# Attention phase: moving the row-max writes into the query operand from the sync queue to the GpSimd queue

A Trainium2 kernel in raw Bass, reviewed for correctness before it was run.

## The reference

~~~python
import numpy as np
import jax
import jax.numpy as jnp
def _softmax(x, axis=-1):
    return jax.nn.softmax(x, axis=axis)
def _gelu(x):
    return jax.nn.gelu(x, approximate=True)
def _silu(x):
    return jax.nn.silu(x)
def _sigmoid(x):
    return jax.nn.sigmoid(x)
def _layernorm(x, axis=-1, eps=1e-05):
    m = jnp.mean(x, axis=axis, keepdims=True)
    v = jnp.var(x, axis=axis, keepdims=True)
    return (x - m) / jnp.sqrt(v + eps)
def _scatter_add(tgt, idx, src, axis=0):
    return tgt.at[idx].add(src)
def _segment_sum(src, seg, n):
    return jax.ops.segment_sum(src, seg, n)
kernel_name = 'mk_macaron_d1_jaxref_r8_068b1b'
def setup_inputs(seed: int=0):
    np.random.seed(seed)
    _w = jnp.asarray
    def _L0_attn_setup():
        import jax, jax.numpy as jnp
        import numpy as np
        HEADS = 16
        PHI = (1.0 + np.sqrt(5.0)) / 2.0
        def phi_bias(L):
            pos = jnp.arange(L, dtype=jnp.float32) * PHI % 1.0
            dist = jnp.abs(pos[:, None] - pos[None, :])
            return jnp.log(jnp.exp(-dist) + 1e-08)
        key = jax.random.key(seed)
        k1, k2, k3, k4 = jax.random.split(key, 4)
        B, L, D = (2, 256, 128)
        x = jax.random.normal(k1, (B, L, D), dtype=jnp.float32)
        w_qkv = jax.random.normal(k2, (D, 3 * D), dtype=jnp.float32) * D ** (-0.5)
        w_proj = jax.random.normal(k3, (D, D), dtype=jnp.float32) * D ** (-0.5)
        b_proj = jax.random.normal(k4, (D,), dtype=jnp.float32) * 0.01
        return {'x': x, 'w_qkv': w_qkv, 'w_proj': w_proj, 'b_proj': b_proj}
    _L0_attn_in = _L0_attn_setup()
    def _L0_ffn_setup():
        import jax, jax.numpy as jnp
        import numpy as np
        DIM = 128
        HIDDEN = 512
        E = 8
        B, S = (2, 512)
        key = jax.random.key(seed)
        ks = jax.random.split(key, 8)
        sd = 1.0 / np.sqrt(DIM)
        sh = 1.0 / np.sqrt(HIDDEN)
        return {'x': jax.random.normal(ks[0], (B, S, DIM), dtype=jnp.float32), 'router_w': jax.random.uniform(ks[1], (DIM, E), jnp.float32, -sd, sd), 'router_b': jax.random.uniform(ks[2], (E,), jnp.float32, -sd, sd), 'w1': jax.random.uniform(ks[3], (E, DIM, 2 * HIDDEN), jnp.float32, -sd, sd), 'b1': jax.random.uniform(ks[4], (E, 2 * HIDDEN), jnp.float32, -sd, sd), 'w2': jax.random.uniform(ks[5], (E, HIDDEN, DIM), jnp.float32, -sh, sh), 'b2': jax.random.uniform(ks[6], (E, DIM), jnp.float32, -sh, sh)}
    _L0_ffn_in = _L0_ffn_setup()
    _d = {'L0_attn_x': _L0_attn_in['x'], 'L0_attn_w_qkv': _L0_attn_in['w_qkv'], 'L0_attn_w_proj': _L0_attn_in['w_proj'], 'L0_attn_b_proj': _L0_attn_in['b_proj'], 'L0_ffn_router_w': _L0_ffn_in['router_w'], 'L0_ffn_router_b': _L0_ffn_in['router_b'], 'L0_ffn_w1': _L0_ffn_in['w1'], 'L0_ffn_b1': _L0_ffn_in['b1'], 'L0_ffn_w2': _L0_ffn_in['w2'], 'L0_ffn_b2': _L0_ffn_in['b2']}
    _x0 = _d['L0_attn_x']
    _d['L0_attn_x'] = jax.random.normal(jax.random.fold_in(jax.random.key(seed), 1), (4, 1024, 128), dtype=_x0.dtype)
    del _x0
    return _d
def reference(L0_attn_x, L0_attn_w_qkv, L0_attn_w_proj, L0_attn_b_proj, L0_ffn_router_w, L0_ffn_router_b, L0_ffn_w1, L0_ffn_b1, L0_ffn_w2, L0_ffn_b2):
    def _L0_attn_ref(x, w_qkv, w_proj, b_proj):
        import jax, jax.numpy as jnp
        import numpy as np
        HEADS = 16
        PHI = (1.0 + np.sqrt(5.0)) / 2.0
        def phi_bias(L):
            pos = jnp.arange(L, dtype=jnp.float32) * PHI % 1.0
            dist = jnp.abs(pos[:, None] - pos[None, :])
            return jnp.log(jnp.exp(-dist) + 1e-08)
        B, L, D = x.shape
        H = HEADS
        Dh = D // H
        scale = Dh ** (-0.5)
        qkv = (x @ w_qkv).reshape(B, L, 3, H, Dh)
        q = jnp.transpose(qkv[:, :, 0], (0, 2, 1, 3))
        k = jnp.transpose(qkv[:, :, 1], (0, 2, 1, 3))
        v = jnp.transpose(qkv[:, :, 2], (0, 2, 1, 3))
        attn = jnp.einsum('bhid,bhjd->bhij', q, k) * scale
        attn = attn + phi_bias(L)[None, None]
        attn = jax.nn.softmax(attn, axis=-1)
        out = jnp.einsum('bhij,bhjd->bhid', attn, v)
        out = jnp.transpose(out, (0, 2, 1, 3)).reshape(B, L, D)
        return out @ w_proj + b_proj
    def _L0_ffn_ref(x, router_w, router_b, w1, b1, w2, b2):
        import jax, jax.numpy as jnp
        import numpy as np
        DIM = 128
        HIDDEN = 512
        E = 8
        B, S = (2, 512)
        logits = jnp.einsum('bsd,de->bse', x, router_w) + router_b
        probs = jax.nn.softmax(logits, axis=-1)
        top1 = jnp.argmax(probs, axis=-1)
        out = jnp.zeros_like(x)
        for i in range(E):
            h = jnp.einsum('bsd,df->bsf', x, w1[i]) + b1[i]
            a, g = jnp.split(h, 2, axis=-1)
            y = jnp.einsum('bsh,hd->bsd', a * jax.nn.sigmoid(g), w2[i]) + b2[i]
            out = out + jnp.where((top1 == i)[..., None], y, 0.0)
        return out
    x = L0_attn_x
    x = x + 0.5 * _L0_ffn_ref(_layernorm(x, axis=-1), L0_ffn_router_w, L0_ffn_router_b, L0_ffn_w1, L0_ffn_b1, L0_ffn_w2, L0_ffn_b2)
    x = x + _L0_attn_ref(_layernorm(x, axis=-1), L0_attn_w_qkv, L0_attn_w_proj, L0_attn_b_proj)
    x = x + 0.5 * _L0_ffn_ref(_layernorm(x, axis=-1), L0_ffn_router_w, L0_ffn_router_b, L0_ffn_w1, L0_ffn_b1, L0_ffn_w2, L0_ffn_b2)
    return x
_drawn_inputs = setup_inputs
def setup_inputs(seed=0):
    import zlib
    import numpy as np
    out = dict(_drawn_inputs(seed))
    spreads = {}
    factors = {'L0_attn_b_proj': 3.85, 'L0_ffn_b1': 3.219}
    for name, (base, spread) in spreads.items():
        noise = np.random.default_rng([zlib.crc32(name.encode()), seed]).standard_normal(out[name].shape)
        drawn = base * np.exp(spread * noise) if base else spread * noise
        out[name] = jnp.asarray(drawn.astype(out[name].dtype))
    for name, factor in factors.items():
        out[name] = (out[name] * factor).astype(out[name].dtype)
    return out
~~~

## The kernel before

This version passed the check below.

Parts that the change does not touch are left out, as marked.

~~~python
from contextlib import ExitStack
import concourse.bass as bass
from concourse import mybir
P = 128
D = 128
B, L = 4, 1024
NTOK = B * L
NT = NTOK // P
HEADS, DH = 16, 8
NHEAD = B * HEADS
E, HID = 8, 512
ET = NT + E - 1
REGION = NTOK + P
SPARE = E - 1
ROW = {"a": D + 1, "b": 2 * D + 1}
W1 = 2 * HID + 2 * HID // P
KT = L // P
HALF = 512
VW = DH + 1
COMBO = 9 * DH
BIAS0, BIASN = COMBO, 6 * KT
MAX0 = BIAS0 + BIASN
TROWS = MAX0 + 2
QSEQ, KSEQ = "hhhml", "hmlhm"
STORES = len(QSEQ) + len(KSEQ)
QPART = 2
SROWS = 4 * DH
ROWSIZE = DH * 2 * L
HEADSIZE = len(KSEQ) * ROWSIZE
PBLK = L + P
XBUF = 4
NBUF = 4
LN_EPS = 1e-5
ALU = mybir.AluOpType
ACT = mybir.ActivationFunctionType
AX = mybir.AxisListType
# ... lines 37 to 39 left out
C_ID, C_TRI, C_ONE, C_IOTA, C_BASE, C_CARRY, C_TOK, C_TILE = 0, 128, 256, 384, 392, 400, 440, 472
C_DIAG = C_TILE + ET
C_END = C_DIAG + KT * P
class Mem:
    def __init__(self, nc, ctx):
        self.nc, self.ctx = nc, ctx
    def sb(self, name, shape, dt=F32):
        return self.ctx.enter_context(self.nc.sbuf_tensor(name, shape, dt))
    def ps(self, name, shape, dt=F32):
        return self.ctx.enter_context(self.nc.psum_tensor(name, shape, dt))
    def sem(self, name):
        return self.ctx.enter_context(self.nc.semaphore(name))
def scatter_group(nc, pool, d, g, xn, n):
    row = ROW[g.turn]
    for t in range(4 * n, 4 * n + 4):
        pool.indirect_dma_start(
            out=d.sorted[g.turn], out_offset=bass.IndirectOffsetOnAxis(ap=g.pos[:, t:t + 1], axis=0),
            in_=xn[:, t * row:(t + 1) * row], in_offset=None).then_inc(g.s_put, 16)
# ... lines 58 to 107 left out
def phase_tokens(nc, d, g, tag):
    groups = NT // 4
    first, attend, last_part = tag == "first", tag == "attend", tag == "last"
    with ExitStack() as ctx:
# ... lines 112 to 164 left out
        def _(sp):
# ... lines 166 to 193 left out
            if attend:
                load_results(sp, d, yb, s_src)
                for n in range(NBUF):
                    sp.dma_start(g.qop[n][BIAS0:MAX0, :], d.qbias).then_inc(g.s_init, 16)
                    sp.dma_start(g.kop[n][BIAS0:TROWS, :], d.kbias).then_inc(g.s_init, 16)
                for n in range(groups):
                    b, c = half(n)
# ... lines 201 to 216 left out
        @block.gpsimd
        def _(pool):
            def both_parities(n):
                b, c = half(n)
                pool.wait_ge(s_num_in[b], 64)
                nc.gpsimd.tensor_tensor(num[:, b % 2, 0, c], num[:, b % 2, 0, c], num[:, b % 2, 1, c],
                                        ALU.add).then_inc(s_num, 1)
            for t in range(-4, groups):
                if last_part and live(t + 4):
                    both_parities(t + 4)
                if attend and live(t + 4):
                    pool.wait_ge(s_src[t + 4], 16)
                    x = g.x[:, cols(t + 4)]
                    nc.gpsimd.tensor_tensor(x, yb[:, cols(t + 4)], x, ALU.add).then_inc(s_new, 1)
                if not attend and live(t):
                    pool.wait_ge(s_pos, t + 1)
                    scatter_group(nc, pool, d, g, xn_rows, t)
                if attend and live(t):
                    for z in range(2):
                        pool.wait_ge(s_mid, 2 * t + z + 1)
                        nc.gpsimd.tensor_tensor(part[:, t % 2, z, 2, :], rest[:, t % 2, z, :],
                                                part[:, t % 2, z, 1, :], ALU.subtract).then_inc(s_part, 1)
            if not attend:
                pool.wait_ge(g.s_put, 16 * NT)
        @block.vector
        def _(dve):
# ... lines 243 to 474 left out
def phase_experts(nc, d, g, tag):
    row_len, to = ROW[tag], d.results[tag]
    with ExitStack() as ctx:
# ... lines 478 to 492 left out
        S = {n: m.sem(f"s_{n}{tag}") for n in
# ... lines 494 to 497 left out
        T = ET
        LOOPS = (T - 7) // XBUF
        AFTER = XBUF + XBUF * LOOPS
# ... lines 501 to 508 left out
        def live(at, lag):
            return at is None or 0 <= at - lag < T
        def later(at, lag, n):
            return at is None or at - lag >= n
        @block.sync
        def _(sp):
            def step(i, r, at, q):
                if live(at, -3):
                    if later(at, -3, XBUF):
                        sp.wait_ge(S["xt"], i)
                        sp.wait_ge(S["id"], i)
                    n = (r + 3) % XBUF
                    row = sp.value_load(g.trow[0:1, bass.ds(i + 3, 1)], min_val=0,
                                        max_val=E * REGION + (SPARE - 1) * P)
                    sp.dma_start(xs[:, n, :], d.sorted[tag][bass.ds(row, P), :]).then_inc(s_xs[n], 16)
            steps(sp, step)
        @block.gpsimd
        def _(pool):
            def step(i, r, at, q):
                if live(at, 1):
                    s = (r + 1) % 2
                    pool.wait_ge(S["y"], i)
                    pool.sem_inc(S["go"], 1)
                    pool.indirect_dma_start(
                        out=to, in_=y[:, s, :], in_offset=None,
                        bounds_check=NTOK - 1, oob_is_err=False,
                        out_offset=bass.IndirectOffsetOnAxis(
                            ap=ids[:, (r + 3) % XBUF:(r + 3) % XBUF + 1], axis=0)).then_inc(s_st[s], 16)
            steps(pool, step)
            for s in range(2):
                pool.wait_ge(s_st[s], 16 * ((T + 1 - s) // 2))
        @block.tensor
        def _(pe):
            pe.wait_ge(g.s_w, 48)
            def step(i, r, at, q):
                s = r % 2
                if live(at, 0):
                    pe.wait_ge(S["xsT"], i + 1)
                    pe.wait_ge(S["w1s"], i + 1)
                    for a, (ps, used) in enumerate(((psG[s], "sig"), (psA[s], "hid"))):
                        if later(at, 0, 2):
                            pe.wait_ge(S[used], i - 1)
                        for c in range(4):
                            lo = (1 - a) * HID + c * P
                            last = nc.tensor.matmul(ps[:, c * P:(c + 1) * P], w1s[:, s, lo:lo + P],
                                                    xsT[:, s, :], start=True, stop=True)
                        last.then_inc(S["h"], 1)
                if live(at, -1):
                    pe.wait_ge(s_xs[(r + 1) % XBUF], 16 * (q + (r + 1) // XBUF + 1))
                    if later(at, -1, 1):
                        pe.wait_ge(S["xsT"], i + 1)
                    nc.tensor.transpose(psX[:, 0:P], xs[:, (r + 1) % XBUF, 0:D], g.ident)\
                        .then_inc(S["xt"], 1)
                if live(at, 1):
                    e = pe.value_load(g.eid[0:1, bass.ds(i - 1, 1)], min_val=0, max_val=E - 1)
                    pe.wait_ge(S["hid"], i)
                    if later(at, 1, 2):
                        pe.wait_ge(S["y"], i - 2)
                    for c in range(4):
                        last = nc.tensor.matmul(psY[1 - s][:, 0:D], hid[:, 1 - s, c * P:(c + 1) * P],
                                                g.w2[:, bass.ds(e * HID + c * P, P)],
                                                start=(c == 0), stop=(c == 3))
                    last.then_inc(S["yp"], 1)
            steps(pe, step)
        @block.vector
        def _(dve):
            dve.wait_ge(g.s_w, 48)
            nc.vector.tensor_scalar(g.b2[:], g.b2[:], 0.5, None, ALU.mult)
            dve.drain()
            def expert(i):
                return dve.value_load(g.eid[0:1, bass.ds(i, 1)], min_val=0, max_val=E - 1)
            def step(i, r, at, q):
                s = r % 2
                if live(at, -1):
                    e = expert(i + 1)
                    if later(at, -1, 2):
                        dve.wait_ge(S["h"], 2 * i)
                        dve.wait_ge(S["hid"], i)
                    nc.vector.tensor_copy(w1s[:, 1 - s, :], g.w1[:, bass.ds(e * W1, W1)])\
                        .then_inc(S["w1s"], 1)
                    dve.wait_ge(s_xs[(r + 1) % XBUF], 16 * (q + (r + 1) // XBUF + 1))
                    if later(at, -1, XBUF):
                        dve.wait_ge(s_st[1 - s], 16 * (2 * q + (r - 3) // 2 + 1))
                    if tag == "b":
                        nc.vector.tensor_tensor(xb[:, (r + 1) % XBUF, :], g.b2[:, bass.ds(e * D, D)],
                                                xs[:, (r + 1) % XBUF, D + 1:], ALU.add)
                    nc.vector.tensor_copy(ids[:, (r + 1) % XBUF:(r + 1) % XBUF + 1],
                                          xs[:, (r + 1) % XBUF, D:D + 1]).then_inc(S["id"], 1)
                if live(at, 1):
                    if tag == "a":
                        e = expert(i - 1)
                        more = g.b2[:, bass.ds(e * D, D)]
                    else:
                        more = xb[:, (r + 3) % XBUF, :]
                        dve.drain()
                    dve.wait_ge(S["yp"], i)
                    if later(at, 1, 2):
                        dve.wait_ge(s_st[1 - s], 16 * (2 * q + (r - 3) // 2 + 1))
                    last = nc.vector.scalar_tensor_tensor(
                        out=y[:, 1 - s, :], in0=psY[1 - s][:, 0:D], scalar=0.5, in1=more,
                        op0=ALU.mult, op1=ALU.add)
                    last.then_inc(S["y"], 1)
                if live(at, 0):
                    if later(at, 0, 2):
                        dve.wait_ge(S["yp"], i - 1)
                    for c in range(4):
                        if c == 0:
                            dve.wait_ge(S["h"], 2 * i + 2)
                            dve.wait_ge(S["sig"], i + 1)
                        last = nc.vector.scalar_tensor_tensor(
                            out=hid[:, s, c * P:(c + 1) * P], in0=psA[s][:, c * P:(c + 1) * P],
                            scalar=w1s[:, s, 2 * HID + c:2 * HID + c + 1],
                            in1=sig[:, s, c * P:(c + 1) * P], op0=ALU.add, op1=ALU.mult)
                    last.then_inc(S["hid"], 1)
            steps(dve, step)
        @block.scalar
        def _(act):
            nc.scalar.activation(warm[:], g.const[0:1, 0:1], ACT.Sigmoid)
            def step(i, r, at, q):
                s = r % 2
                if live(at, 0):
                    act.wait_ge(S["h"], 2 * i + 1)
                    if later(at, 0, 2):
                        act.wait_ge(S["hid"], i - 1)
                    for c in range(4):
                        b = 2 * HID + 4 + c
                        last = nc.scalar.activation(sig[:, s, c * P:(c + 1) * P],
                                                    psG[s][:, c * P:(c + 1) * P], ACT.Sigmoid,
                                                    bias=w1s[:, s, b:b + 1])
                    last.then_inc(S["sig"], 1)
                if live(at, -1):
                    act.wait_ge(S["xt"], i + 2)
                    if later(at, -1, 2):
                        act.wait_ge(S["h"], 2 * i)
                    nc.scalar.copy(xsT[:, 1 - s, :], psX[:, 0:P]).then_inc(S["xsT"], 1)
            steps(act, step)
def load_sums(sp, d, g, b):
    sums = d.sums.rearrange("(b h) (j e) t -> b j h e t", h=HEADS, j=4)
    for j in range(4):
        a, half = j // 2, j % 2
        sp.dma_start(g.den[half * 64:half * 64 + 64, b % 2, a, :],
                     sums[b, j, :, DH, :].rearrange("h (j q) -> h j q", q=P)).then_inc(g.s_den_in[b], 16)
        sp.dma_start(g.num[:, b % 2, a, half * HALF:(half + 1) * HALF], sums[b, j, :, 0:DH, :])\
            .then_inc(g.s_num_in[b], 16)
def load_max_parts(sp, d, g, head, b):
    for u in range(4):
        q, k = u // 2 * HALF, L + u % 2 * HALF
        src = bass.AP(tensor=d.qk.tensor, offset=head * HEADSIZE + q,
                      ap=[[2 * L, SROWS], [k - q, 2], [1, HALF]])
        sp.dma_start(g.maxop[b][32 * u:32 * u + SROWS, :, :], src).then_inc(g.s_mop[b], 16)
def load_parts(sp, d, g, head, b):
    q = bass.AP(tensor=d.qk.tensor, offset=head * HEADSIZE + QPART * ROWSIZE,
                ap=[[2 * L, 3 * DH], [0, 3], [1, L]])
    k = bass.AP(tensor=d.qk.tensor, offset=head * HEADSIZE + L,
                ap=[[2 * L, 3 * DH], [ROWSIZE, 3], [1, L]])
    sp.dma_start(g.qop[b][0:COMBO, :], q).then_inc(g.s_op[b], 16)
    sp.dma_start(g.kop[b][0:COMBO, :], k).then_inc(g.s_op[b], 16)
def phase_attention(nc, d, g):
    with ExitStack() as ctx:
        m = Mem(nc, ctx)
        qop, kop, s_op, s_init = g.qop, g.kop, g.s_op, g.s_init
        maxop, s_mop = g.maxop, g.s_mop
        prob = [m.sb(f"prob{s}", [P, KT * PBLK]) for s in range(2)]
        vst = [m.sb(f"vst{s}", [P, KT, VW]) for s in range(2)]
        nmax = [m.sb(f"nmax{s}", [P, KT]) for s in range(2)]
        none = m.sb("none", [P, KT])
        mpart = [m.sb(f"mpart{s}", [P, 4, KT], BF16) for s in range(2)]
        mrow = [m.sb(f"mrow{s}", [P, 4 * KT], BF16) for s in range(2)]
        osum = [m.sb(f"osum{s}", [P, HALF]) for s in range(2)]
        psS = [m.ps(f"psS{s}", [P, 2, HALF]) for s in range(2)]
        psE = [m.ps(f"psE{s}", [P, HALF]) for s in range(3)]
        psV = m.ps("psV", [P, HALF])
        s_mr = [m.sem(f"s_mr{n}") for n in range(NBUF)]
        s_one = m.sem("s_one")
        s_s, s_max = m.sem("s_s"), m.sem("s_max")
        s_mp, s_mt = m.sem("s_mp"), m.sem("s_mt")
        s_t, s_exp = m.sem("s_t"), m.sem("s_exp")
        s_diag, s_vst = m.sem("s_diag"), m.sem("s_vst")
        s_pv, s_ev = m.sem("s_pv"), m.sem("s_ev")
        s_os = g.s_os
        block = ctx.enter_context(nc.Block())
        N = NHEAD
        ORDER = [0, 4, 1, 5, 2, 6, 3, 7]
        BANK = [n % 3 for n in range(16)]
        BANK_AGE = [min(a for a in range(1, 17) if BANK[(n - a) % 16] == BANK[n]) for n in range(16)]
        def steps(eng, step, lo, hi):
            for i in range(lo, NBUF):
                step(i, i, i, 0)
            with eng.Fori(0, N // NBUF - 2) as q:
                for k in range(NBUF, 2 * NBUF):
                    step(q * NBUF + k, k, None, q)
            for i in range(N - NBUF, hi):
                step(i, i, i, 0)
        def live(at, head):
            return at is None or 0 <= at + head < N
        def later(at, head, n):
            return at is None or at + head >= n
        def filled(q, r, head):
            return q + (r + head) // NBUF + 1
        @block.sync
        def _(sp):
            def step(i, r, at, q):
                if live(at, 2) and later(at, 0, 0):
                    if later(at, 2, NBUF):
                        sp.wait_ge(s_t, 16 * (i - 1))
                    load_parts(sp, d, g, i + 2, (r + 2) % NBUF)
                if live(at, -2):
                    sp.wait_ge(s_ev, i - 1)
                    sp.dma_start(d.sums[bass.ds(i - 2, 1), :, :].squeeze(),
                                 osum[r % 2][:]).then_inc(s_os[r % 2], 16)
                if live(at, 1):
                    b = (r + 1) % NBUF
                    sp.wait_ge(s_mt, i + 2)
                    for u in range(4):
                        sp.dma_start(qop[b][MAX0:TROWS, :].rearrange("a (t q) -> a t q", q=P)
                                     [:, :, 32 * u:32 * u + 32],
                                     mrow[(r + 1) % 2][32 * u:32 * u + 2 * KT, :]).then_inc(s_mr[b], 16)
                if live(at, 4) and later(at, 0, 0):
                    sp.wait_ge(s_s, 8 * (i + 1))
                    load_max_parts(sp, d, g, i + 4, r % NBUF)
                if at == N - 3:
                    for s in range(2):
                        sp.wait_ge(s_os[s], 16 * (N // 2 - 3 + s))
                    sp.dma_start(g.pickhead[:], d.pickhead).then_inc(g.s_pick, 16)
                    for batch in range(2):
                        load_sums(sp, d, g, batch)
            for s in range(2):
                sp.wait_ge(g.s_out[s], 16 * STORES * (NT // 8))
            steps(sp, step, -3, N + 2)
        @block.tensor
        def _(pe):
            pe.wait_ge(s_init, 16 * 2 * NBUF)
            pe.wait_ge(s_one, 5)
            def step(i, r, at, q):
                def weigh(kt):
                    b = r % NBUF
                    for half in range(2):
                        n = 2 * kt + half
                        if n == 0:
                            pe.wait_ge(s_op[b], 32 * filled(q, r, 0))
                            pe.wait_ge(s_mr[b], 64 * filled(q, r, 0))
                        if later(at, 0, 1) or n >= BANK_AGE[n]:
                            pe.wait_ge(s_exp, 16 * i + n + 1 - BANK_AGE[n])
                        nc.tensor.matmul(psE[BANK[n]][:], kop[b][0:TROWS, kt * P:(kt + 1) * P],
                                         qop[b][0:TROWS, half * HALF:(half + 1) * HALF],
                                         start=True, stop=True).then_inc(s_t, 1)
                def score(n):
                    b, qt, u = (r + 2) % NBUF, ORDER[n], 2 * (n % 2)
                    if n == 0:
                        pe.wait_ge(s_mop[b], 64 * filled(q, r, 2))
                    if later(at, 2, 1) or n >= 2:
                        pe.wait_ge(s_max, 8 * (i + 2) + n - 1)
                    for half in range(2):
                        lo = 32 * (u + half)
                        last = nc.tensor.matmul(psS[n % 2][:, half, :],
                                                maxop[b][lo:lo + SROWS, 0, qt % 4 * P:(qt % 4 + 1) * P],
                                                maxop[b][lo:lo + SROWS, 1, :], start=True, stop=True)
                    last.then_inc(s_s, 1)
                def gather(p):
                    if p == 0:
                        pe.wait_ge(s_vst, i)
                        if later(at, -1, 1):
                            pe.wait_ge(s_ev, i - 1)
                    if p in (0, 2):
                        pe.wait_ge(s_diag, 2 * i - 1 + p // 2)
                        pe.wait_ge(s_exp, 16 * i - 8 + 8 * (p // 2))
                    for j in range(4):
                        k, half = 2 * p + j // 2, j % 2
                        last = nc.tensor.matmul(
                            psV[32 * j:32 * j + VW, :], vst[(r + 1) % 2][:, k, :],
                            prob[(r + 1) % 2][:, k * PBLK + half * HALF:k * PBLK + (half + 1) * HALF],
                            start=(p == 0), stop=(p == 3))
                    if p == 3:
                        last.then_inc(s_pv, 1)
                for p in range(4):
                    if live(at, 0):
                        weigh(2 * p)
                    if live(at, 2):
                        score(2 * p)
                        score(2 * p + 1)
                    if live(at, 0):
                        weigh(2 * p + 1)
                    if live(at, -1):
                        gather(p)
            steps(pe, step, -2, N + 1)
        @block.vector
        def _(dve):
            nc.vector.memset(psV[:], 0.0).then_inc(s_one, 1)
            for s in range(2):
                nc.vector.memset(vst[s][:, :, DH:VW], 1.0).then_inc(s_one, 1)
            for s in range(2):
                nc.vector.memset(mpart[s][:, 2:4, :], 0.0).then_inc(s_one, 1)
            def step(i, r, at, q):
                for n in range(KT):
                    if n == 2 and live(at, 1):
                        dve.wait_ge(s_mp, i + 2)
                        if later(at, 1, 2):
                            dve.wait_ge(s_mr[(r + 3) % NBUF], 64 * filled(q, r, -1))
                        nc.vector.transpose(mrow[(r + 1) % 2][:],
                                            mpart[(r + 1) % 2][:].rearrange("p a t -> p (a t)"))\
                            .then_inc(s_mt, 1)
                    if live(at, 2):
                        qt = ORDER[n]
                        dve.wait_ge(s_s, 8 * (i + 2) + n + 1)
                        if n == 0 and later(at, 2, 2):
                            dve.wait_ge(s_mp, i + 1)
                        nc.vector.tensor_reduce(nmax[r % 2][:, qt:qt + 1], psS[n % 2][:], AX.XY, ALU.max,
                                                negate=True).then_inc(s_max, 1)
            steps(dve, step, -2, 63)
        @block.scalar
        def _(act):
            def step(i, r, at, q):
                for n in range(16):
                    if live(at, 0):
                        act.wait_ge(s_t, 16 * i + n + 1)
                        if n == 0 and later(at, 0, 2):
                            act.wait_ge(s_pv, i - 1)
                        kt, half = n // 2, n % 2
                        lo = kt * PBLK + half * HALF
                        nc.scalar.activation(prob[r % 2][:, lo:lo + HALF], psE[BANK[n]][:],
                                             ACT.Exp).then_inc(s_exp, 1)
                    if n == 0 and live(at, -2):
                        act.wait_ge(s_pv, i - 1)
                        if later(at, -2, 2):
                            act.wait_ge(s_os[r % 2], 16 * (2 * q + r // 2 - 1))
                        nc.scalar.copy(osum[r % 2][:], psV[:]).then_inc(s_ev, 1)
            steps(act, step, -1, 66)
        @block.gpsimd
        def _(pool):
            pool.wait_ge(s_one, 5)
            nc.gpsimd.memset(none[:], 0.0)
            x = g.x[:].rearrange("p (t d) -> p t d", d=D)
            nc.gpsimd.tensor_tensor(x, x, g.bproj[:].unsqueeze(1).to_broadcast([P, NT, D]), ALU.add)
            pool.drain()
            diag = g.const[:, C_DIAG:C_DIAG + KT * P].rearrange("p (k q) -> p k q", q=P)
            def step(i, r, at, q):
                if live(at, 1):
                    mp, nm = mpart[(r + 1) % 2], nmax[(r + 1) % 2]
                    pool.wait_ge(s_max, 8 * (i + 2))
                    if later(at, 1, 2):
                        pool.wait_ge(s_mt, i)
                    if later(at, 0, 2):
                        pool.wait_ge(s_pv, i - 1)
                    nc.gpsimd.tensor_tensor(mp[:, 0, :], nm[:], none[:], ALU.add)
                    pool.drain()
                    nc.gpsimd.tensor_tensor(mp[:, 1, :], nm[:], mp[:, 0, :], ALU.subtract).then_inc(s_mp, 1)
                if live(at, 0):
                    if not live(at, 1):
                        pool.wait_ge(s_pv, i - 1)
                    nc.gpsimd.tensor_copy(
                        vst[r % 2][:, :, 0:DH].unsqueeze(1),
                        g.v[:, bass.ds(i, 1), :, :]).then_inc(s_vst, 1)
                    for h in range(2):
                        pool.wait_ge(s_exp, 16 * i + 8 * (h + 1))
                        dst = diag_blocks(prob[r % 2], h)
                        nc.gpsimd.tensor_tensor(dst, dst, diag[:, 4 * h:4 * h + 4, :],
                                                ALU.mult).then_inc(s_diag, 1)
            def diag_blocks(pr, h):
                full = pr[:, 0:P]
                return bass.AP(tensor=full.tensor, offset=4 * h * (PBLK + P),
                               ap=[list(full.ap[0]), [PBLK + P, 4], [1, P]])
            steps(pool, step, -1, 64)
class Names:
    pass
def build(nc, ins, out):
    d, g = Names(), Names()
    d.x, d.w_qkv, d.w_proj, d.b_proj, d.router_w, d.router_b = ins[0:6]
    d.w1, d.w2, d.b2, d.const, d.padding, d.pickhead, d.qbias, d.kbias = ins[6:14]
    d.sorted = {turn: nc.dram_tensor(f"sorted_{turn}", (E * REGION + SPARE * P, ROW[turn]), F32,
                                     kind="Internal").ap() for turn in "ab"}
    d.y = nc.dram_tensor("results", (NTOK, D), F32, kind="Internal").ap()
    d.results = {"a": d.y, "b": out}
    d.sums = nc.dram_tensor("weighted_sums", (NHEAD, P, HALF), F32, kind="Internal").ap()
    d.qk = nc.dram_tensor("qk_parts", (NHEAD, len(KSEQ), DH, 2, L), BF16, kind="Internal").ap()
    with ExitStack() as ctx:
        m = Mem(nc, ctx)
        g.x = m.sb("x", [P, NT * D])
        g.const = m.sb("const", [P, C_END])
        g.ident = g.const[:, C_ID:C_ID + P]
        g.wr = m.sb("wr", [P, E])
        g.br = m.sb("br", [P, E])
        g.wqkv = m.sb("wqkv", [P, 3 * D])
        g.wproj = m.sb("wproj", [P, D])
        g.bproj = m.sb("bproj", [P, D])
        g.s_spare, g.s_later = m.sem("s_spare"), m.sem("s_later")
        g.pos = m.sb("pos", [P, NT], I32)
        g.eid = m.sb("eid", [1, ET], I32)
        g.trow = m.sb("trow", [1, ET], I32)
        def experts_memory(tag, ectx):
            em = Mem(nc, ectx)
            g.w1, g.w2 = em.sb(f"w1{tag}", [P, E * W1]), em.sb(f"w2{tag}", [P, E * HID])
            g.b2 = em.sb(f"b2{tag}", [P, E * D])
            g.s_w = em.sem(f"s_w{tag}")
            g.s_put = em.sem(f"s_put{tag}")
            g.turn = tag
        with ExitStack() as ectx:
            experts_memory("a", ectx)
            phase_tokens(nc, d, g, "first")
            phase_experts(nc, d, g, "a")
        g.num, g.den = m.sb("num", [P, 2, 2, L]), m.sb("den", [P, 2, 2, P])
        g.pickhead = m.sb("pickhead", [P, KT * P])
        g.s_num_in = [m.sem(f"s_num_in{b}") for b in range(B)]
        g.s_den_in = [m.sem(f"s_den_in{b}") for b in range(B)]
        g.s_os = [m.sem(f"s_os{s}") for s in range(2)]
        g.s_pick = m.sem("s_pick")
        with ExitStack() as actx:
            am = Mem(nc, actx)
            g.v = am.sb("v", [P, NHEAD, KT, DH])
            g.qop = [am.sb(f"qop{n}", [TROWS, L], BF16) for n in range(NBUF)]
            g.kop = [am.sb(f"kop{n}", [TROWS, L], BF16) for n in range(NBUF)]
            g.maxop = [am.sb(f"maxop{n}", [P, 2, HALF], BF16) for n in range(NBUF)]
            g.s_mop = [am.sem(f"s_mop{n}") for n in range(NBUF)]
            g.s_op = [am.sem(f"s_op{n}") for n in range(NBUF)]
            g.s_init = am.sem("s_init")
            g.s_out = [am.sem(f"s_out{s}") for s in range(2)]
            phase_tokens(nc, d, g, "attend")
            phase_attention(nc, d, g)
        with ExitStack() as ectx:
            experts_memory("b", ectx)
            phase_tokens(nc, d, g, "last")
            phase_experts(nc, d, g, "b")
def kernel(L0_attn_x, L0_attn_w_qkv, L0_attn_w_proj, L0_attn_b_proj, L0_ffn_router_w, L0_ffn_router_b,
           L0_ffn_w1, L0_ffn_b1, L0_ffn_w2, L0_ffn_b2):
    import numpy as np
    import ml_dtypes
    import concourse.bacc as bacc
    from concourse.bass_utils import run_bass_kernel_spmd
    bf16 = ml_dtypes.bfloat16
    phi = np.float32((1.0 + np.sqrt(5.0)) / 2.0)
    pos = (np.arange(L, dtype=np.float32) * phi) % np.float32(1.0)
    order = np.argsort(pos, kind="stable")
    p = pos[order]
    def parts(a):
        hi = a.astype(bf16)
        mid = (a - hi.astype(np.float32)).astype(bf16)
        lo = (a - hi.astype(np.float32) - mid.astype(np.float32)).astype(bf16)
        return hi, mid, lo
    tile = np.arange(L) // P
    qbias = np.zeros((6, KT, L), bf16)
    kbias = np.zeros((6 * KT + 2, L), bf16)
    for t in range(KT):
        sign = np.where(tile <= t, np.float32(1), np.float32(-1))
        for a, part in enumerate(parts(p)):
            qbias[a, t] = (sign * part.astype(np.float32)).astype(bf16)
            qbias[3 + a, t] = (-sign).astype(bf16)
            kbias[a * KT + t] = (tile == t).astype(bf16)
            kbias[(3 + a) * KT + t] = np.where(tile == t, part.astype(np.float32), np.float32(0)).astype(bf16)
    kbias[6 * KT:] = np.ones((2, L), bf16)
    const = np.zeros((P, C_END), np.float32)
    const[:, C_ID:C_ID + P] = np.eye(P)
    const[:, C_TRI:C_TRI + P] = np.triu(np.ones((P, P)), 1)
    const[:, C_ONE:C_ONE + P] = 1.0
    pickhead = np.zeros((2, HEADS, KT // 2, KT, HEADS, DH), np.float32)
    for h in range(HEADS):
        for k in range(KT):
            pickhead[k // (KT // 2), h, k % (KT // 2), k, h] = 1.0
    padding = np.zeros(((E + SPARE) * P, ROW["b"]), np.float32)
    padding[:, D] = NTOK + np.arange((E + SPARE) * P)
    for t in range(KT):
        pt = p[t * P:(t + 1) * P].astype(np.float64)
        const[:, C_DIAG + t * P:C_DIAG + (t + 1) * P] = np.exp(-2.0 * np.maximum(0.0, pt[None, :] - pt[:, None]))
    const[:, C_IOTA:C_IOTA + E] = np.arange(E) - E
    const[0, C_BASE:C_BASE + E] = np.arange(E) * REGION
    const[:, C_CARRY:C_CARRY + 5 * E] = np.tile([0.0, 1.0, 1.0, 1.0, 1.0], E)
    const[:, C_TOK:C_TOK + NT] = np.arange(P)[:, None] * NT + np.arange(NT)
    const[:, C_TILE:C_TILE + ET] = np.arange(ET) * P
    def tiled(a):
        return np.ascontiguousarray(a.reshape(NT, P, D).transpose(1, 0, 2)).reshape(P, NT * D)
    arrays = {
        "x": tiled(np.asarray(L0_attn_x)[:, order, :]),
        "w_qkv": np.asarray(L0_attn_w_qkv), "w_proj": np.asarray(L0_attn_w_proj),
        "b_proj": np.asarray(L0_attn_b_proj),
        "router_w": np.asarray(L0_ffn_router_w), "router_b": np.asarray(L0_ffn_router_b),
        "w1": np.concatenate([np.asarray(L0_ffn_w1).transpose(1, 0, 2),
                              np.asarray(L0_ffn_b1).reshape(E, 2 * HID // P, P).transpose(2, 0, 1)],
                             axis=2).reshape(P, E * W1),
        "w2": np.ascontiguousarray(np.asarray(L0_ffn_w2).reshape(E, HID // P, P, D).transpose(2, 0, 1, 3))
                .reshape(P, E * HID),
        "b2": np.asarray(L0_ffn_b2).reshape(E * D),
        "const": const, "padding": padding, "pickhead": pickhead.reshape(P, KT * P),
        "qbias": qbias.reshape(6 * KT, L), "kbias": kbias,
    }
    arrays = {f"in_{n}": np.ascontiguousarray(a) for n, a in arrays.items()}
    nc = bacc.Bacc("TRN2", target_bir_lowering=False, num_devices=1)
    ins = [nc.dram_tensor(n, a.shape, mybir.dt.from_np(a.dtype), kind="ExternalInput").ap()
           for n, a in arrays.items()]
    out = nc.dram_tensor("out_x", (NTOK, D), F32, kind="ExternalOutput").ap()
    build(nc, ins, out)
    r = run_bass_kernel_spmd(nc, [arrays], core_ids=[0])
    y = np.asarray(r.results[0]["out_x"]).reshape(P, NT, D).transpose(1, 0, 2).reshape(B, L, D)
    back = np.empty_like(order)
    back[order] = np.arange(L)
    return y[:, back, :]
~~~

## The change

The four small DMAs that copy each head's transposed row maxima from `mrow` into the last two rows of `qop` move from the SP queue to the Pool queue. SP then no longer stalls on `s_mt` between operand loads and result stores. Pool already produces the split maxima that the transpose consumes, so it issues the copies after the `vst` copy and before the diagonal multiplies. A new wait on `s_t` replaces the protection of `qop` that SP's own program order used to give.

~~~diff
--- before.py
+++ after.py
@@ -715,15 +715,8 @@
                 if live(at, -2):
                     sp.wait_ge(s_ev, i - 1)
                     sp.dma_start(d.sums[bass.ds(i - 2, 1), :, :].squeeze(),
                                  osum[r % 2][:]).then_inc(s_os[r % 2], 16)
-                if live(at, 1):
-                    b = (r + 1) % NBUF
-                    sp.wait_ge(s_mt, i + 2)
-                    for u in range(4):
-                        sp.dma_start(qop[b][MAX0:TROWS, :].rearrange("a (t q) -> a t q", q=P)
-                                     [:, :, 32 * u:32 * u + 32],
-                                     mrow[(r + 1) % 2][32 * u:32 * u + 2 * KT, :]).then_inc(s_mr[b], 16)
                 if live(at, 4) and later(at, 0, 0):
                     sp.wait_ge(s_s, 8 * (i + 1))
                     load_max_parts(sp, d, g, i + 4, r % NBUF)
                 if at == N - 3:
@@ -857,8 +850,18 @@
                         pool.wait_ge(s_pv, i - 1)
                     nc.gpsimd.tensor_copy(
                         vst[r % 2][:, :, 0:DH].unsqueeze(1),
                         g.v[:, bass.ds(i, 1), :, :]).then_inc(s_vst, 1)
+                if live(at, 1):
+                    if later(at, 1, NBUF):
+                        pool.wait_ge(s_t, 16 * (i - 2))
+                    b = (r + 1) % NBUF
+                    pool.wait_ge(s_mt, i + 2)
+                    for u in range(4):
+                        pool.dma_start(qop[b][MAX0:TROWS, :].rearrange("a (t q) -> a t q", q=P)
+                                     [:, :, 32 * u:32 * u + 32],
+                                     mrow[(r + 1) % 2][32 * u:32 * u + 2 * KT, :]).then_inc(s_mr[b], 16)
+                if live(at, 0):
                     for h in range(2):
                         pool.wait_ge(s_exp, 16 * i + 8 * (h + 1))
                         dst = diag_blocks(prob[r % 2], h)
                         nc.gpsimd.tensor_tensor(dst, dst, diag[:, 4 * h:4 * h + 4, :],
~~~

## The check

The check is the build for the chip, then a run in the instruction-level simulator with its race detector on. The run must end, and the outputs must be finite and agree with the reference within bounds. The ways it can end:

A. it passes
B. a data race: two accesses to the same memory (SBUF, PSUM or DRAM) that nothing orders, a PSUM bank conflict among them
C. a semaphore race: a wait that different increments can meet, or an increment or clear that is not ordered with a wait and can change what the wait sees
D. deadlock or hang: instructions wait on each other for ever, whether the build finds the cycle, the simulator stops, or the run times out
E. NaN or inf turns up in an output or on the way
F. wrong values: finite, but they differ from the reference by more than the check allows
G. a read of memory that was never written or still holds another tile's data, or an access out of bounds
H. the build refuses the kernel: no space, an operand or instruction that the hardware rules do not allow, or a check of the builder such as low-precision accumulation
I. the chip stops the program with an error

## The review, before the run

**Reuse of `qop[b][MAX0:TROWS]`.** At step i the DMA fills the buffer of head i+1, which head i-3 read last. On SP this was covered by the wait `16 * (i - 1)` before `load_parts`. Pool now has its own wait, `pool.wait_ge(s_t, 16 * (i - 2))`. PE increments `s_t` on each of 16 matmuls per head, so that value means heads 0 to i-3 are finished.

The guard `later(at, 1, NBUF)` first holds at i = 3, which fills head 4 and waits for 16, the end of head 0. Heads 0 to 3 take fresh buffers. `load_parts` and the bias loads write partitions 0:72 and 72:120, which are disjoint from 120:122.

**`mrow`.** DVE writes it. Pool waits `s_mt >= i + 2`, which is the transpose of head i+1. DVE overwrites that slot at step i+2, after waiting for `s_mr` of head i+1 in full. This pair does not depend on the issuing queue.

**`s_mr` counts.** There are four DMAs of 16 per head, so 64 per fill. PE waits `64 * filled(q, r, 0)` and DVE waits `64 * filled(q, r, -1)`. At DVE step 62, r = 62 gives index 1 and 64·16, which is head 61's sixteenth fill.

The next increments on the same semaphore belong to four heads later. They come after PE passed its wait (through `s_t`) and after DVE passed its own (through the later `s_mt`). No wait can be met by another head's increments.

**Trip range.** Pool runs steps -1 to 63. `live(at, 1)` holds for -1 to 62, so heads 0 to 63 each get one set. Inside the `Fori`, i runs 4 to 59, and `b` and the `mrow` slot come from the static `k`.

**Deadlock, the place deserving least trust.** Pool now blocks on `s_mt >= i + 2` before the diagonal multiply of head i.
- The transpose sits at n == 2 of DVE step i. It needs `s_mp >= i + 2`, which Pool raised earlier in the same step. It also needs `s_mr` of head i-1, issued at Pool step i-2.
- DVE must first reduce n = 0 and 1 of head i+2. PE scores these at p = 0 of its step i, after `weigh(0)` of head i.
- `weigh(0)` needs `s_mr` of head i, issued at Pool step i-1. `BANK_AGE[0]` is 1, so it also needs `s_exp >= 16i`, all exponentials of head i-1.
- PE step i-1 needs only the diagonal products of head i-2.
- The diagonal product of head i is first needed by `gather` in PE step i+1. Nothing before `s_mt = i + 2` depends on it, so there is no cycle.
- At i = -1, PE step -1 scores head 1 without `weigh` or `gather`. At i = 62, DVE only transposes. Both ends close.

**Ordering that SP lost.** SP's remaining work has its own waits: `s_t` for `load_parts`, `s_ev` for the store, `s_s` for `load_max_parts` and `s_os` before `load_sums`. PE waits `s_ev` itself before reusing `psV`. ACT waits `s_os` before reusing `osum`. None relied on SP's old `s_mt` wait.

**Initial loads.** PE waits `s_init` before scoring, and the chain `s_s`, `s_max`, `s_mp`, `s_mt` still orders those loads before Pool's DMA.

**Legality.** The Trainium skill's page "DMA: Bandwidth & Descriptors" says a DMA issued from GpSimd uses software descriptor generation, while only the plain DMA transpose is limited to the SP and ACT queues. This is a plain bf16 copy between SBUF tensors with unchanged access patterns. The [2, 8, 32] destination against the [16, 32] source was accepted before. PSUM is not touched.

**Numerics and uninitialised reads.** The same bytes reach the same rows before PE reads them, and the wait on 64 per fill covers all 128 columns of each tile.

**Remaining doubt.** A builder or simulator difference for plain Pool DMAs in a loop is the main one. Indirect Pool DMAs already run in a loop in `phase_experts`.

Chances: A 90%, B 2%, C 2%, D 3%, E 0.5%, F 1%, G 0.5%, H 1%, I 0%.

Forecast: A

## The result

The version failed with a data race.

~~~text
RaceCondition: Single-core race (core 0)
WRITE(prob0) without proper synchronization with prior op READ(part_attend) that updates s_out0 to 528, but this WRITE only waited on s_out0 >= 480. The prior op is SDMA packets on HWDGE queue of SP (qSPDynamicHW) engines 0,1,2,3,4,5,6,7,8,9,10,11,12,13,14,15 (#155 on engine 0).
Prior Instruction I-2576 :  SP DMACopy out=[dt.bfloat16@qk_parts_set+3964928:[[81920, 16], [2048, 8], [1, 512]]] in=[dt.bfloat16@part_attend_set:[[6144, 128], [1, 1], [1, 512]]] queue=qSPDynamicHW mode=Copy oob_is_err=True cce_op=AluOpType.bypass single_packet=False ant_dge_precooked=False  update:S[s_out0]+=16
Current Instruction I-4968 : ACT Activation wait:S[s_t]>=10 out=[dt.float32@prob0_set+5120:[[9216, 128], [1, 512]]] in=[dt.float32@psE0_set:[[512, 128], [1, 512]], 0, 1, 0] func=ActivationFunctionType.Exp  update:S[s_exp]++1
~~~

## The repair

A later version passed the same check. Against the failing version:

~~~diff
--- before.py
+++ after.py
@@ -673,19 +673,19 @@
         nmax = [m.sb(f"nmax{s}", [P, KT]) for s in range(2)]
         none = m.sb("none", [P, KT])
         mpart = [m.sb(f"mpart{s}", [P, 4, KT], BF16) for s in range(2)]
         mrow = [m.sb(f"mrow{s}", [P, 4 * KT], BF16) for s in range(2)]
         osum = [m.sb(f"osum{s}", [P, HALF]) for s in range(2)]
         psS = [m.ps(f"psS{s}", [P, 2, HALF]) for s in range(2)]
         psE = [m.ps(f"psE{s}", [P, HALF]) for s in range(3)]
         psV = m.ps("psV", [P, HALF])
         s_mr = [m.sem(f"s_mr{n}") for n in range(NBUF)]
-        s_one = m.sem("s_one")
+        s_one, s_go = m.sem("s_one"), m.sem("s_go")
         s_s, s_max = m.sem("s_s"), m.sem("s_max")
         s_mp, s_mt = m.sem("s_mp"), m.sem("s_mt")
         s_t, s_exp = m.sem("s_t"), m.sem("s_exp")
         s_diag, s_vst = m.sem("s_diag"), m.sem("s_vst")
         s_pv, s_ev = m.sem("s_pv"), m.sem("s_ev")
         s_os = g.s_os
         block = ctx.enter_context(nc.Block())
         N = NHEAD
         ORDER = [0, 4, 1, 5, 2, 6, 3, 7]
@@ -823,18 +823,21 @@
                     if n == 0 and live(at, -2):
                         act.wait_ge(s_pv, i - 1)
                         if later(at, -2, 2):
                             act.wait_ge(s_os[r % 2], 16 * (2 * q + r // 2 - 1))
                         nc.scalar.copy(osum[r % 2][:], psV[:]).then_inc(s_ev, 1)
             steps(act, step, -1, 66)
         @block.gpsimd
         def _(pool):
             pool.wait_ge(s_one, 5)
+            pool.wait_ge(s_init, 16 * 2 * NBUF)
+            for s in range(2):
+                pool.wait_ge(g.s_out[s], 16 * STORES * (NT // 8))
             nc.gpsimd.memset(none[:], 0.0)
             x = g.x[:].rearrange("p (t d) -> p t d", d=D)
             nc.gpsimd.tensor_tensor(x, x, g.bproj[:].unsqueeze(1).to_broadcast([P, NT, D]), ALU.add)
             pool.drain()
             diag = g.const[:, C_DIAG:C_DIAG + KT * P].rearrange("p (k q) -> p k q", q=P)
             def step(i, r, at, q):
                 if live(at, 1):
                     mp, nm = mpart[(r + 1) % 2], nmax[(r + 1) % 2]
                     pool.wait_ge(s_max, 8 * (i + 2))
@@ -850,18 +853,19 @@
                         pool.wait_ge(s_pv, i - 1)
                     nc.gpsimd.tensor_copy(
                         vst[r % 2][:, :, 0:DH].unsqueeze(1),
                         g.v[:, bass.ds(i, 1), :, :]).then_inc(s_vst, 1)
                 if live(at, 1):
                     if later(at, 1, NBUF):
                         pool.wait_ge(s_t, 16 * (i - 2))
                     b = (r + 1) % NBUF
                     pool.wait_ge(s_mt, i + 2)
+                    pool.sem_inc(s_go, 1)
                     for u in range(4):
                         pool.dma_start(qop[b][MAX0:TROWS, :].rearrange("a (t q) -> a t q", q=P)
                                      [:, :, 32 * u:32 * u + 32],
                                      mrow[(r + 1) % 2][32 * u:32 * u + 2 * KT, :]).then_inc(s_mr[b], 16)
                 if live(at, 0):
                     for h in range(2):
                         pool.wait_ge(s_exp, 16 * i + 8 * (h + 1))
                         dst = diag_blocks(prob[r % 2], h)
                         nc.gpsimd.tensor_tensor(dst, dst, diag[:, 4 * h:4 * h + 4, :],
~~~

## Which parts matter

Each of these was run through the same check:

- only the part of the repair at lines 682 to 682 (from `s_one = m.sem("s_one")`) of the failing version: failed with a data race, as before
- only the part of the repair at lines 832 to 832 (from `nc.gpsimd.memset(none[:], 0.0)`) of the failing version: passed the check

## Why

**The fault.** The change removed the only route by which SP's wait at the top of `phase_attention` reached the first exponentials. SP still executes `sp.wait_ge(g.s_out[s], 16 * STORES * (NT // 8))` before `steps(sp, step, -3, N + 2)`. The value is 16 × 10 × (32 // 8) = 640 on each of `s_out0` and `s_out1`, which means every store counted on them has finished reading its source. No other shown line of `phase_attention` waits on `s_out`.

**The old route.** SP waited for 640, then issued the four `mrow` DMAs. Those raised `s_mr`, and PE's `weigh` waited for `64 * filled(q, r, 0)`. PE then raised `s_t`, and ACT's `Exp` waited on it. Every write to `prob` therefore came after the stores, though no line says so.

**The new route.** Pool issues the `mrow` DMAs and waits on `s_max`, `s_mp`'s consumer `s_mt`, and `s_t`, never on `s_out`. SP's remaining DMAs do not cover the gap for head 0. `load_parts` runs only with `later(at, 0, 0)` and starts at head 2, and `load_max_parts` starts at head 4. The operands of head 0 come from lines that are left out. PE and ACT can thus work through head 0 while SP is still waiting for 640.

**The message.** `wait:S[s_t]>=10` is `16 * i + n + 1` with i = 0 and n = 9. There kt = 4 and half = 1, so `lo` = 4 × 1152 + 512 = 5120, the printed offset in `prob0`.

The reader updates `s_out0` to 528 = 33 × 16. Three groups of 10 stores make 480, so it is the third store of the fourth group. Its destination offset 3964928 is 48 × 81920 + 2 × 16384, which is part 2 of heads 48 to 63, the last batch. The writer's known value of 480 stops just short of that group. The wait that gives 480 is not visible. It is consistent with reuse of a double-buffered slot of `part`.

`part` is a buffer of `phase_tokens` and `prob` one of `phase_attention`. The report shows that they share SBUF bytes.

**The repair.** The part at line 832 alone passed. It makes Pool wait for `s_init` and for 640 on both `s_out` semaphores before its `memset` of `none`, right after its `s_one` wait. Pool's `s_mp` for head 0, and its `mrow` DMA for head 0, now follow those waits. The chain through `s_mr`, `weigh`, `s_t` and `Exp` is closed again. This is a cure: 640 is the full completion count of the stores.

The declaration of `s_go` alone still failed with a data race. `pool.sem_inc(s_go, 1)` was not run alone, but the passing part lacks it, and no shown line waits on `s_go`. The cure does not need it.

**Not settled.** The `s_init` and `s_out` waits were not run apart. The message names `s_out0`, and `s_init` already reaches Pool through PE's wait, `s_s` and `s_max`, so the `s_out` loop is very probably the effective half. That half alone is not run. Why the tool reports n = 9 and no earlier write is not settled either; it probably depends on the SBUF layout, which is not printed.

## On a chip

Yes in principle: if ACT's `Exp` lands on `part` bytes that a store has not yet read, `qk_parts` of the last batch receives exponentials and later heads come out wrong without any error. The Trainium skill's page "DMA: Bandwidth & Descriptors" says that only the full semaphore count shows a DMA's completion, and nothing in the shown code makes ACT wait for it before the exponentials of head 0. How often the timing would expose it is shown by nothing above.

## The review in hindsight

The review missed it and gave B 2%. The step that went wrong is under "Ordering that SP lost": "SP's remaining work has its own waits", ending "None relied on SP's old `s_mt` wait." That asks who loses SP's old `s_mt` wait. No paragraph asks what PE, ACT and Pool lose when the DMA that raises `s_mr` no longer follows SP's wait on `g.s_out`.

The answer was visible. Directly above `steps(sp, step, -3, N + 2)` SP waits for `g.s_out`, and no other engine in `phase_attention` does. That `g.s_out` is made outside both phases and waited on inside `phase_attention` suggests that stores of `phase_tokens` may still be in flight when attention starts. Tracing head 0 would have shown that `load_parts` begins at head 2, so `s_mr` was the sole carrier of that wait to `weigh(0)` and on to `prob`.

The paragraph "Initial loads" did this kind of trace for `s_init` and stopped one semaphore short. The review also treated buffers only by name within the phase, and did not consider that `prob` could lie on memory freed by `phase_tokens`, whose `part` the Pool code shows. Its counts for `s_mr`, `mrow`, `qop` reuse and the deadlock walk are not contradicted by any run.

## What to carry to other kernels

When a DMA moves to another queue, list every wait that the old issuing engine executed before it, including waits ahead of the loop, and find which other engines depended on them through the DMA's semaphore. Trace the first trips separately, because prologue guards such as `later(at, 0, 0)` can leave them without the loads that carry the ordering later on. Where a phase reuses SBUF that an earlier phase's stores still read, check for every engine that writes those bytes that some chain of waits orders its writes after the full completion count of those stores.
